# A change to a kernel

A Trainium2 kernel in raw Bass. Each change is traced through the code before it is run; then its result is given, and at the end why.

## The inputs

From the reference program:

~~~python
kernel_name = 'mk_sandwich_d1_jaxref_r4_07a4d1'
_drawn_inputs = setup_inputs
def setup_inputs(seed: int=0):
    np.random.seed(seed)
    _w = jnp.asarray
    def _L0_attn_setup():
        import jax, jax.numpy as jnp
        import numpy as np
        from jax import lax
        BLOCK_LEN = 128
        NEG_INF = -1000000000.0
        key = jax.random.key(seed)
        ks = jax.random.split(key, 8)
        N, L, Dm = (2, 2048, 1024)
        W, H, dh = (256, 16, 64)
        s = lambda fan: 1.0 / np.sqrt(fan)
        return {'inputs': jax.random.normal(ks[0], (N, L, Dm), jnp.float32), 'conv_w': jax.random.normal(ks[1], (3, Dm, 3 * W), jnp.float32) * s(3 * Dm), 'conv_b': jnp.zeros((3 * W,), jnp.float32), 'wq': jax.random.normal(ks[2], (W, H, dh), jnp.float32) * s(W), 'bq': jnp.zeros((H, dh), jnp.float32), 'wk': jax.random.normal(ks[3], (W, H, dh), jnp.float32) * s(W), 'bk': jnp.zeros((H, dh), jnp.float32), 'wv': jax.random.normal(ks[4], (W, H, dh), jnp.float32) * s(W), 'bv': jnp.zeros((H, dh), jnp.float32), 'wo': jax.random.normal(ks[5], (H, dh, W), jnp.float32) * s(H * dh), 'bo': jnp.zeros((W,), jnp.float32), 'proj_w': jax.random.normal(ks[6], (W, Dm), jnp.float32) * s(W), 'proj_b': jnp.zeros((Dm,), jnp.float32)}
    _L0_attn_in = _L0_attn_setup()
    def _L0_ffn_setup():
        import jax, jax.numpy as jnp
        import numpy as np
        LORA_R = 16
        SCALE = 16.0 / np.sqrt(16.0)
        NUM_EXPERTS = 4
        TOP_K = 2
        IN_F = 1024
        OUT_F = 1024
        key = jax.random.key(seed)
        k_x, k_a, k_b, k_r = jax.random.split(key, 4)
        x = jax.random.normal(k_x, (2, 512, IN_F), dtype=jnp.float32)
        A = jax.random.normal(k_a, (NUM_EXPERTS, LORA_R, IN_F), dtype=jnp.float32) * (1.0 / np.sqrt(IN_F))
        B = jax.random.normal(k_b, (NUM_EXPERTS, OUT_F, LORA_R), dtype=jnp.float32) * 0.02
        Wr = jax.random.normal(k_r, (NUM_EXPERTS, IN_F), dtype=jnp.float32) * 0.02
        return {'x': x, 'A': A, 'B': B, 'Wr': Wr}
    _L0_ffn_in = _L0_ffn_setup()
    _d = {'L0_attn_inputs': _L0_attn_in['inputs'], 'L0_attn_conv_w': _L0_attn_in['conv_w'], 'L0_attn_conv_b': _L0_attn_in['conv_b'], 'L0_attn_wq': _L0_attn_in['wq'], 'L0_attn_bq': _L0_attn_in['bq'], 'L0_attn_wk': _L0_attn_in['wk'], 'L0_attn_bk': _L0_attn_in['bk'], 'L0_attn_wv': _L0_attn_in['wv'], 'L0_attn_bv': _L0_attn_in['bv'], 'L0_attn_wo': _L0_attn_in['wo'], 'L0_attn_bo': _L0_attn_in['bo'], 'L0_attn_proj_w': _L0_attn_in['proj_w'], 'L0_attn_proj_b': _L0_attn_in['proj_b'], 'L0_ffn_A': _L0_ffn_in['A'], 'L0_ffn_B': _L0_ffn_in['B'], 'L0_ffn_Wr': _L0_ffn_in['Wr']}
    _x0 = _d['L0_attn_inputs']
    _d['L0_attn_inputs'] = jax.random.normal(jax.random.fold_in(jax.random.key(seed), 1), (4, 512, 1024), dtype=_x0.dtype)
    del _x0
    return _d
def setup_inputs(seed=0):
    import zlib
    import numpy as np
    out = dict(_drawn_inputs(seed))
    spreads = {'L0_attn_conv_b': (0.0, 0.1),
     'L0_attn_bq': (0.0, 0.1),
     'L0_attn_bk': (0.0, 0.1),
     'L0_attn_bv': (0.0, 0.1),
     'L0_attn_bo': (0.0, 0.1),
     'L0_attn_proj_b': (0.0, 0.1)}
    factors = {}
    for name, (base, spread) in spreads.items():
        noise = np.random.default_rng([zlib.crc32(name.encode()), seed]).standard_normal(out[name].shape)
        drawn = base * np.exp(spread * noise) if base else spread * noise
        out[name] = jnp.asarray(drawn.astype(out[name].dtype))
    for name, factor in factors.items():
        out[name] = (out[name] * factor).astype(out[name].dtype)
    return out
~~~

## The kernel

This version passes the check below. Parts that the changes do not touch are left out, as marked.

~~~python
import concourse.bass as bass
from concourse import mybir
from contextlib import ExitStack
F32 = mybir.dt.float32
I32 = mybir.dt.int32
F32R = mybir.dt.float32r
ALU = mybir.AluOpType
ACT = mybir.ActivationFunctionType
AX = mybir.AxisListType
P = 128
NB, L, D = 4, 512, 1024
TB = L // P
KD = D // P
# ... lines 14 to 23 left out
E, R = 4, 16
ER = E * R
# ... lines 26 to 34 left out
HALVES = KD // HALF
SLOTS = FILT * HALVES
ALL = NC * SLOTS
RAW_SLOTS, SPLIT_SLOTS = 4, 7
SUM_LEAD = 1
SUMS = 3
LOW_ON_DVE_FIRST = {1, 2, 5, 8, 11, 12, 15, 19, 20, 21, 23, 25, 29, 35, 36, 37, 40, 42, 46, 47}
LEAD, SLOW_LEAD, KEEP_LEAD = 5, 3, 2
# ... lines 43 to 60 stand in the diff
TURNS = {3: (0, 1), 4: (2, 3), 5: (4, 5), 6: (6,), 7: (7,)}
def slot_order(b, turn):
# ... lines 63 to 67 left out
def side(b):
    if b < 0:
        return {28 + 2 * t: [("load_x", (1, t))] for t in range(TB)}
    plan = {}
# ... lines 72 to 99 left out
CHUNKS = chunk_names()
# ... lines 101 to 111 left out
LOADED = [k for k, name in enumerate(CHUNKS) if not is_summed(name) and not is_whole(k)]
# ... lines 113 to 118 left out
def low_on_dve(k):
# ... lines 120 to 122 left out
    _, b, c, j, half = name
    turn = C_ORDER.index(c)
    return turn * SLOTS + slot_order(b, turn).index((j, half)) in LOW_ON_DVE_FIRST
class Plan:
    def __init__(self):
# ... lines 128 to 130 left out
        self.bank, self.drain = {}, {}
# ... lines 132 to 134 left out
    def put(self, *stage):
        self.stages.append(stage)
        self.known.add(stage)
    def at(self, name):
        return [s[1:] for s in self.stages if s[0] == name]
    def later(self, ticks, step):
        self.pending.append((self.clock + ticks, step))
    def tick(self):
        self.clock += 1
        due = [p for p in self.pending if p[0] <= self.clock]
        self.pending = [p for p in self.pending if p[0] > self.clock]
        for _, step in due:
            step()
# ... lines 148 to 150 left out
    def take(self, use, kind, *freed):
        turns = self.turns[kind]
        n = len(turns)
        turns.append(freed)
        self.bank[use] = kind, n % 2, turns[n - 2] if n >= 2 else None
    def drained(self, use, kind):
        self.drain[use] = self.turns[kind][-2:]
    def load_chunks(self):
# ... lines 159 to 161 left out
        while self.loaded < len(LOADED):
# ... lines 163 to 166 left out
            if n >= RAW_SLOTS and CHUNKS[LOADED[n - RAW_SLOTS]][:2] == ("conv", 0):
                _, _, c, _, half = CHUNKS[LOADED[n - RAW_SLOTS]]
# ... lines 169 to 212 left out
    def conv(self, b, turn, slot):
        c = C_ORDER[turn]
        if slot == 0 and turn == 1:
            self.drained(("conv", b), "stream")
# ... lines 217 to 224 left out
        for kt in range(KW):
# ... lines 226 to 242 left out
    def project_wo(self, b, h):
        if h == 0:
            self.drained(("project_wo", b), "side")
        self.use_chunk("wo", b, h)
        self.put("project_wo", b, h)
    def project_out(self, b, kinds=("side",) * TB):
        for t, kind in enumerate(kinds):
            for n in range(2):
# ... lines 251 to 253 left out
                self.put("project_out", b, t, n)
                self.put("proj_bias", b, t, n)
    def norm2(self, b, t0, n):
        self.std("ln2", b, t0, n)
    def norm3(self, b, t0, n):
        self.std("ln3", b, t0, n)
    def lora_turn(self, b, t):
        for half in range(2):
# ... lines 262 to 270 stand in the diff
    def lora_out(self, b, t0, n, kinds=("side", "turn")):
        for t, kind in zip(range(t0, t0 + n), kinds):
            for j in range(2):
                self.take(("lora_out", b, t, j), kind, "ln4", b, t, j)
        self.put("lora_out", b, t0, n)
        self.std("ln4", b, t0, n)
    def conv_chunks(self, b, a, z):
        plan = side(b - 1)
# ... lines 279 to 283 left out
    def step(self, stage, *args):
        steps = {
            "project_out": self.project_out, "norm2": self.norm2, "norm3": self.norm3, "lora_turn": self.lora_turn,
            "lora_mid": self.lora_mid, "turn_mid": self.turn_mid, "lora_out": self.lora_out,
        }
        if stage in steps:
            steps[stage](*args)
        else:
            self.put(stage, *args)
    def make(self):
        put = self.put
# ... lines 295 to 305 left out
        for kt in range(KD):
# ... lines 307 to 315 left out
            elif kt == 0:
                self.split_chunks(1)
        put("x_hi", 0, KD - 1)
        put("x_lo", 0, KD - 1)
# ... lines 320 to 325 stand in the diff
            done = 0
# ... lines 327 to 341 stand in the diff
                    self.project_wo(b, i - LAG)
                turns, before = TURNS.get(i, ()) if more else (), TURNS.get(i - 1, ()) if more else ()
# ... lines 344 to 386 left out
                if i == 0 and b and more:
                    for t in (TB - 2, TB - 1):
                        put("load_x", b + 1, t)
                if more and i in FILL:
                    self.conv_chunks(b + 1, done, done + FILL[i])
                    done += FILL[i]
            put("finish_wo", b)
# ... lines 394 to 403 stand in the diff
        self.sem, self.count, self.raised = sem, {e: i + 1 for i, e in enumerate(events)}, 0
    def __call__(self, *event):
        return self.sem, self.count[event]
    def __contains__(self, event):
        return event in self.count
    def now(self, *event):
        self.raised += 1
        assert self.count[event] == self.raised, event
        return self.sem, 1
# ... lines 413 to 423 left out
    def wait_ge(self, sem, value):
        if self.seen.get(sem.name, 0) < value:
            self.engine.wait_ge(sem, value)
            self.seen[sem.name] = value
def build(nc, x, conv_w, wq, wk, wv, wo, proj_w, biases, proj_b, aw, b_t, out):
    with ExitStack() as ctx:
        def sb(name, shape, dt=F32):
            return ctx.enter_context(nc.sbuf_tensor(name, shape, dt))
        def sem(name):
            return ctx.enter_context(nc.semaphore(name))
        ident = sb("ident", [P, P])
# ... lines 435 to 440 left out
        aw_sb = sb("aw_sb", [P, KD, ER + E])
# ... lines 442 to 461 left out
        o_lo = sb("o_lo", [P, L], F32R)
        po_hi = sb("po_hi", [P, KW, L], F32R)
        po_lo = sb("po_lo", [P, KW, L], F32R)
        work = [sb(f"work{t}", [P, D]) for t in range(TB)]
        y = [v[:, t, :] for t in range(TB)]
        x3_t = prob_t[:, :, :].rearrange("p g (k n) -> p (g k) n", n=P)
# ... lines 468 to 473 left out
        norms = {}
        for name in ("ln1", "ln2", "ln3", "ln4"):
            norms[name] = (sb(name + "_mv", [P, TB, 2]), sb(name + "_r", [P, TB]), sb(name + "_nmr", [P, TB]))
# ... lines 477 to 483 stand in the diff
        rank = sb("rank", [P, TB, E])
        gtop = sb("gtop", [P, TB])
# ... lines 486 to 492 stand in the diff
        conv_banks = [bank[2:4], bank[0:2]]
        banks_of = {"stream": bank[0:2], "v": bank[2:4], "turn": bank[4:6], "side": bank[6:8]}
        kept_pairs = nc.dram_tensor("kept_pairs", (len(KEPT), P, 2, CHUNK), F32, kind="Internal").ap()
        plan = Plan()
        stages, at = plan.stages, plan.at
# ... lines 498 to 512 left out
        tiles = lambda name: [(b, t) for b, t0, n in at(name) for t in range(t0, t0 + n)]
# ... lines 514 to 516 left out
        chunk_used = Signal(sem("chunk_used"), plan.over)
# ... lines 518 to 522 left out
        proj_part = Signal(sem("proj_part"), [s for s in at("project_out") if s[1] < TB - 1])
        x3_turned = Signal(sem("x3_turned"), tiles_by_half("lora_turn"))
# ... lines 525 to 530 stand in the diff
        split_high = Signal(sem("split_high"), at("split"))
        m12_out = Signal(sem("m12_out"), at("conv_out"))
        c_high = Signal(sem("c_high"), at("conv_split"))
        v_out = Signal(sem("v_out"), at("project_v"))
        q_out = Signal(sem("q_out"), [(b, h) for b, h, j in at("project_qk") if j == 0])
# ... lines 536 to 542 stand in the diff
        moe_done = Signal(sem("moe_done"), tiles("out_shift"))
        lora_high = Signal(sem("lora_high"), [(i,) for i in range(2)])
        stats_done = Signal(sem("stats_done"), [
            e for s in stages for e in {
                "x_stats": lambda b, t: [("ln1", b, t)],
                "proj_bias": lambda b, t, n: [("ln2", b, t, n)],
                "x1_stats": lambda b, t0, n: [("ln3", b, t) for t in range(t0, t0 + n)],
                "lora_out": lambda b, t0, n: [("ln4", b, t, j) for t in range(t0, t0 + n) for j in range(2)],
            }.get(s[0], lambda *a: [])(*s[1:])])
        std_steps = Signal(sem("std_steps"), [s + (i,) for s in at("std") for i in range(3 + 3 * NEWTON_STEPS + (s[0] == "ln4"))])
# ... lines 553 to 566 left out
        rtotal_done = Signal(sem("rtotal_done"), at("normalise"))
        prob_t_full = Signal(sem("prob_t_full"), heads("turn_prob"))
# ... lines 569 to 574 stand in the diff
        shifted = Signal(sem("shifted"), at("gates"))
        mid2_full = Signal(sem("mid2_full"), at("gates"))
        ln4_added = Signal(sem("ln4_added"), [(b, t, j) for b, t in tiles("out_scale") for j in range(2)])
# ... lines 578 to 583 stand in the diff
        split_low_pool = Signal(sem("split_low_pool"), [(k,) for (k,) in at("split") if not low_on_dve(k)])
        m12_summed = Signal(sem("m12_summed"), [s + (i,) for s in at("conv_out") for i in range(2)])
# ... lines 586 to 589 left out
        s_tap1 = [[sem(f"s_tap1_{i}_{h}") for h in range(HALVES)] for i in range(2)]
        s_small, s_lora = sem("s_small"), sem("s_lora")
# ... lines 592 to 595 left out
        for stage, *a in stages:
# ... lines 597 to 606 left out
            elif stage == "load_x":
                work_full.expect(s_work[a[1]], "x", *a)
            elif stage == "load_residual":
                work_full.expect(s_work[a[1]], "residual", *a)
            elif stage == "store":
                for t in (a[1], a[1] + 1):
                    stored.expect(s_out[t], a[0], t)
        x_scaled = lambda b, t: x_scaled_act(b, t) if t < TB // 2 else x_scaled_dve(b, t)
# ... lines 615 to 620 stand in the diff
        proj_done = lambda b, t, n: proj_part(b, t, n) if t < TB - 1 else chunk_used(NUMBER["proj", b, n, KW - 1])
        c_turn = lambda c: C_ORDER.index(c)
        norm_done = lambda norm, b, t: next(std_done(*s[:3]) for s in at("std") if s[:2] == (norm, b) and s[2] <= t < s[2] + s[3])
        mid_ready = lambda b, t: next(mid_t_full(*s) for s in at("turn_mid") if s[0] == b and s[1] <= t < s[1] + s[2])
# ... lines 625 to 631 stand in the diff
            def take(use):
                kind, i, freed = plan.bank[use]
                if freed:
                    w.wait_ge(*bank_free(*freed))
                return banks_of[kind][i]
            def drained(use):
                for freed in plan.drain[use]:
# ... lines 639 to 651 left out
            def turn_x(b, kt):
                w.wait_ge(*ident_steps("full"))
                dst = take(("turn_x", b, kt))
# ... lines 655 to 658 left out
            def set_up():
                w.wait_ge(s_small, 3 * 16)
            def conv(b, turn, slot):
# ... lines 662 to 671 left out
                acc = (outer_bank[:, 0:L2], inner_bank[:, 0:L2], m2_bank[:, L2:L], m3_bank[:, L2:L])[j]
# ... lines 673 to 680 left out
            def project_v(b, n, t):
                if n == 0 and t == 0:
                    w.wait_ge(*conv_added(b, NC - 2))
                acc = take(("project_v", b, n, t))
# ... lines 685 to 694 left out
            def project_qk(b, h, j):
# ... lines 696 to 698 left out
                acc = take(("project_qk", b, h, j))
# ... lines 700 to 721 left out
            def turn_prob(b, h):
                for g in range(2):
                    dst = take(("turn_prob", b, h, g))
# ... lines 725 to 728 left out
            def attend(b, h):
                acc = take(("attend", b, h))
# ... lines 731 to 747 left out
            def project_out(b, t, n):
                acc = take(("project_out", b, t, n))
                toks = slice(t * P, (t + 1) * P)
                for kt in range(KW):
                    k, wh, wl = use_chunk("proj", b, n, kt)
                    w.wait_ge(*po_low_done(b, kt))
                    ins = mm3(acc[:, :], po_hi[:, kt, toks], po_lo[:, kt, toks], wh[:, :], wl[:, :], kt == 0, kt == KW - 1)
                    if t == TB - 1:
                        ins.then_inc(*chunk_used.now(k))
# ... lines 757 to 775 stand in the diff
                for i in range(n):
                    ins = pe.transpose(dst[:, i * P:(i + 1) * P], mid2[:, t0 + i, :].bitcast(F32), ident[:, :])
                ins.then_inc(*mid_turned.now(b, t0, n))
            def lora_out(b, t0, n):
                w.wait_ge(*mid_ready(b, t0))
                w.wait_ge(*lora_low(1))
                for t in range(t0, t0 + n):
                    for j in range(2):
                        acc = take(("lora_out", b, t, j))
                        cols = slice(j * 512, (j + 1) * 512)
                        pe.matmul(acc[:, :], mid_t[:, t, :], lora_b[0][:, cols], start=True, stop=False)
                        pe.matmul(acc[:, :], mid_t[:, t, :], lora_b[1][:, cols], start=False, stop=True).then_inc(*delta.now(b, t, j))
# ... lines 788 to 794 stand in the diff
                    run[stage](*args)
        def scalar_program(act):
            w = Waits(act)
            def scale_row(norm, b, t, dst, src):
                _, rr, nmr = norms[norm]
                w.wait_ge(*norm_done(norm, b, t))
                return act.activation(dst, src, ACT.Identity, bias=nmr[:, t:t + 1], scale=rr[:, t:t + 1])
            def scale_x(b, t):
                if t < TB // 2:
                    scale_row("ln1", b, t, work[t][:, :], work[t][:, :]).then_inc(*x_scaled_act.now(b, t))
            def small_on_act():
                w.wait_ge(s_small, 3 * 16)
            def copy_x(b, kt):
                w.wait_ge(*x_turned(b, kt))
                if b or kt >= 2:
                    w.wait_ge(*filt_pool(*back(KD, b, kt, 2)))
                    w.wait_ge(*filt_dve(*back(KD, b, kt, 2)))
                dst = banks_of["turn"][plan.bank["turn_x", b, kt][1]]
                act.activation(xt[kt % 2][:, 1:L + 1], dst[:, :], ACT.Copy).then_inc(*xt_full.now(b, kt))
# ... lines 814 to 846 left out
            def conv_split(b, turn):
# ... lines 848 to 850 left out
                elif b:
                    w.wait_ge(*v_full(b - 1, 1, TB - 1))
                w.wait_ge(*conv_added(b, turn))
                act.activation(c_hi[:, c, :], conv_out, ACT.Copy).then_inc(*c_high.now(b, turn))
            def project_v(b, n, t):
# ... lines 856 to 862 stand in the diff
                    kind, i, _ = plan.bank["project_qk", b, h, j]
                    w.wait_ge(*qk_done(b, h, 0))
                    if h:
                        w.wait_ge(*scored(b, h - 1, 1))
                    act.activation(q_t[:, :], banks_of[kind][i][:, :], ACT.Identity, bias=head_bias(0, h)).then_inc(*q_out.now(b, h))
# ... lines 868 to 874 left out
            def attend(b, h):
                kind, i, _ = plan.bank["attend", b, h]
# ... lines 877 to 879 left out
                act.activation(o_hi[:, :], banks_of[kind][i][:, :], ACT.Identity, bias=head_bias(2, h)).then_inc(*o_high.now(b, h))
            def finish_wo(b):
# ... lines 882 to 890 stand in the diff
                    w.wait_ge(*x3_turned(b, t, half))
                    if t:
                        w.wait_ge(*mid_done(b, t - 1))
                    act.activation(x3_t[:, half * 4:(half + 1) * 4, :], banks_of[kind][i][:, :].rearrange("p (k n) -> p k n", n=P),
                                   ACT.Copy).then_inc(*x3_t_full.now(b, t, half))
            def gates(b, t0, n):
# ... lines 897 to 899 left out
            def turn_mid(b, t0, n):
                kind, i, _ = plan.bank["turn_mid", b, t0]
                w.wait_ge(*mid_turned(b, t0, n))
                act.activation(mid_t[:, t0:t0 + n, :], banks_of[kind][i][:, 0:n * P].rearrange("p (t n) -> p t n", n=P),
                               ACT.Copy).then_inc(*mid_t_full.now(b, t0, n))
            def out_shift(b, t0, n):
                _, _, nmr = norms["ln4"]
                for t in range(t0, t0 + n):
                    w.wait_ge(*ln4_added(b, t, 1))
                    act.activation(work[t][:, :], work[t][:, :], ACT.Identity, bias=nmr[:, t:t + 1]).then_inc(*moe_done.now(b, t))
            def store(b, t0, n):
                for t in range(t0, t0 + n):
                    w.wait_ge(*moe_done(b, t))
                    act.dma_start(out[b * TB + t], work[t][:, :]).then_inc(s_out[t], 16)
# ... lines 914 to 917 left out
                act.dma_start(kept_pairs[KEPT_AT[weights_of(CHUNKS[k])], :, :, 0:n], w_pair[i][:, :, 0:n].bitcast(F32)).then_inc(s_kept[i], 16)
            run = {
# ... lines 920 to 926 stand in the diff
                    run[stage](*args)
        def vector_program(dve):
            w = Waits(dve)
            def std(norm, b, t0, n):
                mv, rr, nmr = norms[norm]
                ts = slice(t0, t0 + n)
                r, h, u = rr[:, ts], varh[:, ts], newton[:, ts]
                step = [0]
# ... lines 935 to 961 left out
            def x_stats(b, t):
                w.wait_ge(*work_full("x", b, t))
                both_halves(t, work[t]).then_inc(*stats_done.now("ln1", b, t))
            def scale_x(b, t):
                if t >= TB // 2:
                    _, rr, nmr = norms["ln1"]
                    w.wait_ge(*norm_done("ln1", b, t))
                    dve.tensor_scalar(work[t][:, :], work[t][:, :], rr[:, t:t + 1], nmr[:, t:t + 1],
                                      ALU.mult, ALU.add).then_inc(*x_scaled_dve.now(b, t))
            def filter_x(b, kt):
# ... lines 972 to 975 left out
                if b and (b > 1 or kt):
                    w.wait_ge(*f_low(*back(KD, b, kt, 1)))
                elif b or kt >= 2:
                    w.wait_ge(*f_low(*back(KD, b, kt, 2)))
# ... lines 980 to 985 left out
            def sum_(k):
                _, b, c, j, half = CHUNKS[k]
                cols = slice(half * CHUNK, (half + 1) * CHUNK)
                src = raw_of(k)
                if j == 3:
# ... lines 991 to 996 left out
                    dve.tensor_tensor(outer[:, cols], raw_of(first)[:, :], src[:, :], ALU.add).then_inc(*outer_full.now(c, half))
                elif j in (1, 2):
# ... lines 999 to 1004 left out
                    dve.tensor_tensor(src, outer[:, cols], tap1[c_turn(c) % 2][:, cols],
                                      ALU.add if j == 1 else ALU.subtract).then_inc(*sum_full.now(k))
# ... lines 1007 to 1017 left out
            def set_up():
                w.wait_ge(s_small, 3 * 16)
                w.wait_ge(*mask_steps("full"))
                w.wait_ge(*before_steps(E - 1))
            def conv_add(b, turn):
# ... lines 1023 to 1028 left out
                w.wait_ge(s_small, 3 * 16)
                w.wait_ge(*m12_summed(b, turn, 0))
                dve.scalar_tensor_tensor(out=conv_out[:, 0:L:2], in0=outer_bank[:, 0:L2], scalar=conv_bias(c),
                                         in1=m12_sums[:, 0, :], op0=ALU.add, op1=ALU.add).then_inc(*even_out.now(b, turn))
                w.wait_ge(*m12_summed(b, turn, 1))
                dve.scalar_tensor_tensor(out=conv_out[:, 1:L:2], in0=m12_sums[:, 1, :], scalar=conv_bias(c),
                                         in1=m3_bank[:, L2:L], op0=ALU.add, op1=ALU.subtract).then_inc(*conv_added.now(b, turn))
# ... lines 1036 to 1039 left out
            def project_qk(b, h, j):
                if j:
                    kind, i, _ = plan.bank["project_qk", b, h, j]
# ... lines 1043 to 1045 left out
                    dve.tensor_scalar(k_t[:, :], banks_of[kind][i][:, :], head_bias(1, h), None, ALU.add).then_inc(*k_out.now(b, h))
            def scores(b, h):
                for g in range(2):
# ... lines 1049 to 1056 left out
                    dve.tensor_scalar(ntop[:, g, :], top[:, g, :], -QK_SCALE, None, ALU.mult).then_inc(*ntop_done.now(b, h, g))
# ... lines 1058 to 1060 left out
            def turn_prob(b, h):
                for g in range(2):
                    kind, i, _ = plan.bank["turn_prob", b, h, g]
# ... lines 1064 to 1066 left out
                    dve.tensor_copy(prob_t[:, g, :], banks_of[kind][i][:, :]).then_inc(*prob_t_full.now(b, h, g))
            def attend(b, h):
                kind, i, _ = plan.bank["attend", b, h]
                w.wait_ge(*o_high(b, h))
                dve.scalar_tensor_tensor(out=o_lo[:, :], in0=banks_of[kind][i][:, :], scalar=head_bias(2, h), in1=o_hi[:, :].bitcast(F32),
                                         op0=ALU.add, op1=ALU.subtract).then_inc(*o_low_done.now(b, h))
            def finish_wo(b):
                for m in range(KW):
                    w.wait_ge(*po_high(b, m))
                    dve.scalar_tensor_tensor(out=po_lo[:, m, :], in0=wo_banks[m][:, :], scalar=out_bias(m), in1=po_hi[:, m, :].bitcast(F32),
                                             op0=ALU.add, op1=ALU.subtract).then_inc(*po_low_done.now(b, m))
            def proj_bias(b, t, n):
                kind, i, _ = plan.bank["project_out", b, t, n]
# ... lines 1080 to 1082 left out
                dve.tensor_tensor(half, banks_of[kind][i][:, :], projb[:, n * 512:(n + 1) * 512], ALU.add).then_inc(*attn_out.now(b, t, n))
                w.wait_ge(*attn_out(b, t, n))
                dve.bn_stats(stats[:, t, n, :], half).then_inc(*stats_done.now("ln2", b, t, n))
            def add_norm2(b, t0, n):
                _, rr, _ = norms["ln2"]
                w.wait_ge(*norm_done("ln2", b, t0))
                for t in range(t0, t0 + n):
                    w.wait_ge(*work_full("residual", b, t))
                    dve.scalar_tensor_tensor(out=work[t][:, :], in0=y[t], scalar=rr[:, t:t + 1], in1=work[t][:, :],
                                             op0=ALU.mult, op1=ALU.add).then_inc(*x1_done.now(b, t))
            def x1_stats(b, t0, n):
# ... lines 1094 to 1107 stand in the diff
                own = logits[:, ts, :].rearrange("p t (i o) -> p t i o", o=1).broadcast_to(wide)
                other = logits[:, ts, :].rearrange("p t (o j) -> p t o j", o=1).broadcast_to(wide)
                spread = lambda a, m: a[:, ts].rearrange("p (t o) -> p t o", o=1).broadcast_to([P, n, m])
                step = [0]
                def link(ins):
                    event = (b, t0, n, step[0])
                    ins.then_inc(*gate_steps.now(*event))
                    w.wait_ge(*gate_steps(*event))
                    step[0] += 1
                for t in range(t0, t0 + n):
                    w.wait_ge(*logits_out(b, t))
                link(dve.tensor_reduce(gtop[:, ts], logits[:, ts, :], AX.X, ALU.max))
                dve.tensor_tensor(gexp[:, ts, :], logits[:, ts, :], spread(gtop, E), ALU.subtract).then_inc(*shifted.now(b, t0, n))
# ... lines 1121 to 1138 left out
            def lora_out(b, t0, n):
                for t in range(t0, t0 + n):
                    for j in range(2):
                        kind, i, _ = plan.bank["lora_out", b, t, j]
                        w.wait_ge(*delta(b, t, j))
                        dve.bn_stats(stats[:, t, j, :], banks_of[kind][i][:, :]).then_inc(*stats_done.now("ln4", b, t, j))
            def out_scale(b, t0, n):
                _, rr, _ = norms["ln4"]
                w.wait_ge(*norm_done("ln4", b, t0))
                for t in range(t0, t0 + n):
                    for j in range(2):
                        kind, i, _ = plan.bank["lora_out", b, t, j]
                        half = work[t][:, j * 512:(j + 1) * 512]
                        dve.scalar_tensor_tensor(out=half, in0=banks_of[kind][i][:, :], scalar=rr[:, t:t + 1], in1=half,
                                                 op0=ALU.mult, op1=ALU.add).then_inc(*ln4_added.now(b, t, j))
            run = {
                "std": std, "x_stats": x_stats, "scale_x": scale_x, "filter_x": filter_x, "x_lo": x_lo, "sum": sum_, "split": split,
# ... lines 1156 to 1162 stand in the diff
                    run[stage](*args)
        def gpsimd_program(pool):
            w = Waits(pool)
            def constants():
                pool.memset(ident[:, :], 0.0).then_inc(*ident_steps.now("zero"))
                pool.memset(mask[:, :], 0.0).then_inc(*mask_steps.now("zero"))
                w.wait_ge(*ident_steps("zero"))
                pool.affine_select(out=ident[:, :], in_=ident[:, :], compare_op=ALU.not_equal, fill=1.0,
                                   base=0, pattern=[[-1, P]], channel_multiplier=1).then_inc(*ident_steps.now("full"))
# ... lines 1172 to 1177 stand in the diff
                pool.memset(before[:, :, :, :], 0.0).then_inc(*before_steps.now(0))
                w.wait_ge(*before_steps(0))
                for i in range(1, E):
                    pool.memset(before[:, :, i, 0:i], 1.0).then_inc(*before_steps.now(i))
            def filter_x(b, kt):
# ... lines 1183 to 1186 left out
                if b and (b > 1 or kt):
                    w.wait_ge(*f_low(*back(KD, b, kt, 1)))
                elif b or kt >= 2:
                    w.wait_ge(*f_low(*back(KD, b, kt, 2)))
                pool.tensor_tensor(buf[:, 0, :], d[0], d[2], ALU.subtract)
                pool.tensor_tensor(buf[:, 1, :], d[1], d[2], ALU.add).then_inc(*filt_pool.now(b, kt))
# ... lines 1193 to 1204 left out
            def normalise(b, h, g):
                w.wait_ge(*rtotal_done(b, h, g))
                pool.tensor_tensor(prob[:, g, :, :], prob[:, g, :, :],
                                   rtotal[:, g, :].rearrange("p (t o) -> p t o", o=1).broadcast_to([P, TB, P]),
                                   ALU.mult).then_inc(*prob_full.now(b, h, g))
# ... lines 1210 to 1215 left out
        def sync_program(sp):
# ... lines 1217 to 1229 left out
            def load(k):
# ... lines 1231 to 1233 left out
                if n >= RAW_SLOTS:
# ... lines 1235 to 1237 left out
                    if CHUNKS[earlier][:2] == ("conv", 0):
                        _, _, c, j, half = CHUNKS[earlier]
                        w.wait_ge(*outer_full(c, half))
                by_tile = slot[:, :].rearrange("p (k n) -> p k n", k=HALF)
                if name[0] == "conv":
                    _, b, c, j, half = name
# ... lines 1244 to 1247 left out
                elif name[0] == "v":
                    _, b, half, kt = name
                    sp.dma_start(slot[:, :], wv[kt * P:(kt + 1) * P, half * 512:(half + 1) * 512]).then_inc(full, 16)
                elif name[0] == "proj":
                    _, b, half, kt = name
# ... lines 1253 to 1265 left out
            def load_x(b, t):
# ... lines 1267 to 1325 left out
~~~

## The check

Each version is built for the chip and then run in the instruction-level simulator with its race detector on. The run must end, and the outputs must be finite and agree with the reference within bounds. A version can fail by a data race, a semaphore race, a deadlock, NaN or inf, wrong values, a read of memory that it has not written, or a refusal by the build. The simulator fills memory that was never written with NaN and refuses most reads of bytes that still belong to an earlier tile.

## Change 1, to the kernel above

~~~diff
--- before.py
+++ after.py
@@ -43,18 +43,19 @@
 LAG = 3
 SIDE = [
     (9, "project_out", ("side", "turn") * 2), (10, "norm2", 0, TB), (12, "add_norm2", 0, 1), (13, "add_norm2", 1, 1),
-    (14, "add_norm2", 2, 1), (15, "add_norm2", 3, 1), (16, "x1_stats", 0, 1), (17, "x1_stats", 1, 1), (18, "x1_stats", 2, 1),
-    (19, "x1_stats", 3, 1), (20, "norm3", 0, TB), (23, "scale3", 0, 2), (24, "scale3", 2, 2),
-    (26, "lora_turn", 0), (28, "lora_mid", 0), (28, "lora_turn", 1), (30, "lora_mid", 1), (30, "lora_turn", 2),
-    (32, "lora_mid", 2), (32, "lora_turn", 3), (34, "lora_mid", 3), (35, "gates", 0, TB), (38, "turn_mid", 0, TB),
-    (39, "lora_out", 0, 2), (43, "out_scale", 0, 2), (44, "lora_out", 2, 2), (44, "out_shift", 0, 2), (45, "store", 0, 2),
+    (14, "add_norm2", 2, 1), (15, "add_norm2", 3, 1), (16, "x1_stats", 0, 1), (16, "lora_turn", 0), (17, "x1_stats", 1, 1),
+    (18, "x1_stats", 2, 1), (18, "lora_mid", 0), (18, "lora_turn", 1), (19, "x1_stats", 3, 1), (20, "norm3", 0, TB),
+    (20, "lora_mid", 1), (20, "lora_turn", 2), (22, "mid_out", 0), (22, "mid_out", 1), (22, "lora_mid", 2), (22, "lora_turn", 3),
+    (24, "lora_mid", 3), (25, "mid_out", 2), (25, "mid_out", 3), (26, "gates", 0, TB), (29, "turn_mid", 0, TB),
+    (30, "lora_out", 0, 2), (34, "out_scale", 0, 2), (35, "lora_out", 2, 2), (35, "out_shift", 0, 2), (36, "store", 0, 2),
+    (39, "out_scale", 2, 2), (40, "out_shift", 2, 2), (41, "store", 2, 2),
 ]
 TAIL = [
-    ("project_out", ("side", "side", "stream", "stream")), ("norm2", 0, 2), ("add_norm2", 0, 2), ("x1_stats", 0, 2), ("norm3", 0, 2),
-    ("norm2", 2, 2), ("scale3", 0, 2), ("add_norm2", 2, 2), ("lora_turn", 0), ("lora_mid", 0), ("tick",), ("x1_stats", 2, 2),
-    ("norm3", 2, 2), ("lora_turn", 1), ("lora_mid", 1), ("tick",), ("scale3", 2, 2), ("gates", 0, 2), ("lora_turn", 2),
-    ("lora_mid", 2), ("tick",), ("lora_turn", 3), ("lora_mid", 3), ("tick",), ("turn_mid", 0, 2), ("gates", 2, 2),
-    ("lora_out", 0, 2, ("side", "v")), ("turn_mid", 2, 2), ("lora_out", 2, 2, ("stream", "turn")),
+    ("project_out", ("side", "side", "stream", "stream")), ("norm2", 0, TB), ("add_norm2", 0, 1), ("lora_turn", 0),
+    ("add_norm2", 1, 1), ("lora_mid", 0), ("lora_turn", 1), ("x1_stats", 0, 1), ("add_norm2", 2, 1), ("lora_mid", 1), ("lora_turn", 2),
+    ("x1_stats", 1, 1), ("add_norm2", 3, 1), ("lora_mid", 2), ("lora_turn", 3), ("x1_stats", 2, 1), ("x1_stats", 3, 1),
+    ("lora_mid", 3), ("norm3", 0, TB), ("mid_out", 0), ("mid_out", 1), ("mid_out", 2), ("mid_out", 3), ("gates", 0, TB),
+    ("turn_mid", 0, TB), ("lora_out", 0, 4, ("v", "v", "stream", "stream")),
     ("out_scale", 0, 2), ("out_shift", 0, 2), ("store", 0, 2), ("out_scale", 2, 2), ("out_shift", 2, 2), ("store", 2, 2),
 ]
 FILL = {HP: 2, HP + 1: 3, HP + 2: 3}
@@ -262,9 +263,9 @@
             self.take(("lora_turn", b, t, half), "turn", "x3_t", b, t, half)
         self.put("lora_turn", b, t)
     def lora_mid(self, b, t):
-        self.take(("lora_mid", b, t), "side", "logits", b, t)
+        if t % 2 == 0:
+            self.take(("lora_mid", b, t), "side", "logits", b, t + 1)
         self.put("lora_mid", b, t)
-        self.later(1, lambda: self.put("mid_out", b, t))
     def turn_mid(self, b, t0, n):
         self.take(("turn_mid", b, t0), "turn", "mid_t", b, t0, n)
         self.put("turn_mid", b, t0, n)
@@ -320,6 +321,8 @@
         done = HALF - 1
         put("lora_weights")
         put("set_up")
+        self.take(("aw_sum",), "turn", "aw_sum")
+        put("aw_sum")
         for b in range(NB):
             more = b + 1 < NB
             self.conv_chunks(b, done, ALL)
@@ -327,15 +330,9 @@
             for t in range(TB):
                 self.tick()
                 self.project_v(b, 0, t)
-                if b and t == 0:
-                    put("out_scale", b - 1, 2, 2)
-                    if more:
-                        put("load_x", b + 1, 0)
-                        put("load_x", b + 1, 1)
-                elif b and t == 1:
-                    put("out_shift", b - 1, 2, 2)
-                elif b and t == 2:
-                    put("store", b - 1, 2, 2)
+                if b and t == 0 and more:
+                    put("load_x", b + 1, 0)
+                    put("load_x", b + 1, 1)
             self.settle()
             for i in range(HP + LAG):
                 if i >= LAG:
@@ -394,10 +391,7 @@
             for t in range(TB):
                 put("load_residual", b, t)
         for stage, *args in TAIL:
-            if stage == "tick":
-                self.tick()
-            else:
-                self.step(stage, NB - 1, *args)
+            self.step(stage, NB - 1, *args)
         self.settle()
 class Signal:
     def __init__(self, sem, events):
@@ -477,7 +471,6 @@
         stats = sb("stats", [P, TB, 2, nc.vector.BN_STATS_DIM])
         varh = sb("varh", [P, TB])
         newton = sb("newton", [P, TB])
-        logits = sb("logits", [P, TB, E])
         above = sb("above", [P, TB, E, E])
         tied = sb("tied", [P, TB, E, E])
         before = sb("before", [P, TB, E, E])
@@ -486,7 +479,10 @@
         gexp = sb("gexp", [P, TB, E])
         gate = sb("gate", [P, TB, E])
         gsum = sb("gsum", [P, TB])
-        mid = sb("mid", [P, TB, ER])
+        lora_in = sb("lora_in", [P, TB, ER + E])
+        mid, logits = lora_in[:, :, 0:ER], lora_in[:, :, ER:ER + E]
+        aw_sum = sb("aw_sum", [P, ER + E])
+        aw_shift = sb("aw_shift", [P, TB, ER + E])
         mid2, mid_t = (tile[:, :].rearrange("p (t n) -> p t n", t=TB) for tile in (o_lo, o_hi))
         bank = [ctx.enter_context(nc.psum_tensor(f"bank{i}", [P, 512], F32)) for i in range(8)]
         score_banks, wo_banks = bank[2:4], bank[6:8]
@@ -525,6 +521,7 @@
         mid_done = Signal(sem("mid_done"), at("lora_mid"))
         mid_turned = Signal(sem("mid_turned"), at("turn_mid"))
         delta = Signal(sem("delta"), [(b, t, j) for b, t in tiles("lora_out") for j in range(2)])
+        aw_sum_done = Signal(sem("aw_sum_done"), at("aw_sum"))
         x_scaled_act = Signal(sem("x_scaled_act"), [s for s in at("scale_x") if s[1] < TB // 2])
         xt_full = Signal(sem("xt_full"), at("copy_x"))
         f_high = Signal(sem("f_high"), at("x_hi"))
@@ -536,7 +533,6 @@
         exp_done = Signal(sem("exp_done"), [s[:3] for s in at("exp") if s[3] == 1])
         o_high = Signal(sem("o_high"), at("attend"))
         po_high = Signal(sem("po_high"), [(b, m) for (b,) in at("finish_wo") for m in range(KW)])
-        ln3_done = Signal(sem("ln3_done"), tiles("scale3"))
         x3_t_full = Signal(sem("x3_t_full"), tiles_by_half("lora_turn"))
         gexp_done = Signal(sem("gexp_done"), at("gates"))
         mid_t_full = Signal(sem("mid_t_full"), at("turn_mid"))
@@ -569,6 +565,8 @@
         o_low_done = Signal(sem("o_low_done"), at("attend"))
         po_low_done = Signal(sem("po_low_done"), [(b, m) for (b,) in at("finish_wo") for m in range(KW)])
         attn_out = Signal(sem("attn_out"), at("proj_bias"))
+        aw_summed = Signal(sem("aw_summed"), at("aw_sum"))
+        shift_ready = Signal(sem("shift_ready"), at("mid_out"))
         x1_done = Signal(sem("x1_done"), tiles("add_norm2"))
         logits_out = Signal(sem("logits_out"), at("mid_out"))
         gate_steps = Signal(sem("gate_steps"), [s + (i,) for s in at("gates") for i in range(11)])
@@ -578,6 +576,7 @@
         lora_low = Signal(sem("lora_low"), [(i,) for i in range(2)])
         ident_steps = Signal(sem("ident_steps"), [("zero",), ("full",)])
         mask_steps = Signal(sem("mask_steps"), [("zero",), ("full",)])
+        ones_done = Signal(sem("ones_done"), at("constants"))
         pad_done = Signal(sem("pad_done"), [(i, col) for i in range(2) for col in (0, L + 1)])
         before_steps = Signal(sem("before_steps"), [(i,) for i in range(E)])
         filt_pool = Signal(sem("filt_pool"), at("filter_x"))
@@ -615,6 +614,8 @@
         split_low = lambda k: split_low_dve(k) if low_on_dve(k) else split_low_pool(k)
         raw_ready = lambda k: sum_full(k) if k in SUMMED else raw_full(k)
         conv_done = lambda b, turn: chunk_used(NUMBER["conv", b, C_ORDER[turn], J_ORDER[-1], HALVES - 1])
+        mid_place = lambda b, t: (*plan.bank["lora_mid", b, t - t % 2][:2], t % 2 * 256)
+        ones = o_lo[:, 0:P].bitcast(F32)
         v_full = lambda b, n, t: v_part(b, n, t) if t < TB - 1 else chunk_used(NUMBER["v", b, n, KW - 1])
         qk_done = lambda b, h, j: chunk_used(NUMBER["qk", b, h]) if j else q_part(b, h)
         wo_done = lambda b, h: chunk_used(NUMBER["wo", b, h])
@@ -625,7 +626,7 @@
         def bank_free(kind, *event):
             return {
                 "xt": xt_full, "v_out": v_out, "q_out": q_out, "k_out": k_out, "prob_t": prob_t_full, "o_low": o_low_done,
-                "attn_out": attn_out, "x3_t": x3_t_full, "logits": logits_out, "mid_t": mid_t_full, "ln4": ln4_added,
+                "attn_out": attn_out, "x3_t": x3_t_full, "logits": logits_out, "mid_t": mid_t_full, "ln4": ln4_added, "aw_sum": aw_summed,
             }[kind](*event)
         def tensor_program(pe):
             w = Waits(pe)
@@ -757,19 +758,29 @@
                 if t < TB - 1:
                     ins.then_inc(*proj_part.now(b, t, n))
             def lora_turn(b, t):
-                w.wait_ge(*ln3_done(b, t))
+                w.wait_ge(*x1_done(b, t))
                 for half in range(2):
                     dst = take(("lora_turn", b, t, half))
                     for i in range(4):
                         kt = half * 4 + i
-                        ins = pe.transpose(dst[:, i * P:(i + 1) * P], y[t][:, kt * P:(kt + 1) * P], ident[:, :])
+                        ins = pe.transpose(dst[:, i * P:(i + 1) * P], work[t][:, kt * P:(kt + 1) * P], ident[:, :])
                     ins.then_inc(*x3_turned.now(b, t, half))
             def lora_mid(b, t):
-                acc = take(("lora_mid", b, t))
+                if t % 2 == 0:
+                    take(("lora_mid", b, t))
+                kind, i, col = mid_place(b, t)
+                acc = banks_of[kind][i][:, col:col + ER + E]
                 for kt in range(KD):
                     w.wait_ge(*x3_t_full(b, t, kt // 4))
-                    ins = pe.matmul(acc[:, 0:ER + E], x3_t[:, kt, :], aw_sb[:, kt, :], start=kt == 0, stop=kt == KD - 1)
+                    ins = pe.matmul(acc, x3_t[:, kt, :], aw_sb[:, kt, :], start=kt == 0, stop=kt == KD - 1)
                 ins.then_inc(*mid_done.now(b, t))
+            def sum_aw():
+                acc = take(("aw_sum",))
+                w.wait_ge(s_small, 3 * 16)
+                w.wait_ge(*ones_done())
+                for kt in range(KD):
+                    ins = pe.matmul(acc[:, 0:ER + E], ones, aw_sb[:, kt, :], start=kt == 0, stop=kt == KD - 1)
+                ins.then_inc(*aw_sum_done.now())
             def turn_mid(b, t0, n):
                 dst = take(("turn_mid", b, t0))
                 w.wait_ge(*mid2_full(b, t0, n))
@@ -788,7 +799,7 @@
             run = {
                 "turn_x": turn_x, "set_up": set_up, "conv": conv, "project_v": project_v, "project_qk": project_qk, "scores": scores,
                 "turn_prob": turn_prob, "attend": attend, "project_wo": project_wo, "project_out": project_out,
-                "lora_turn": lora_turn, "lora_mid": lora_mid, "turn_mid": turn_mid, "lora_out": lora_out,
+                "lora_turn": lora_turn, "lora_mid": lora_mid, "turn_mid": turn_mid, "lora_out": lora_out, "aw_sum": sum_aw,
             }
             for stage, *args in stages:
                 if stage in run:
@@ -856,7 +867,7 @@
                 kind, i, _ = plan.bank["project_v", b, n, t]
                 w.wait_ge(*v_full(b, n, t))
                 if b:
-                    w.wait_ge(*x3_turned(b - 1, t, 1))
+                    w.wait_ge(*x1_done(b - 1, t))
                 act.activation(v[:, t, n * 512:(n + 1) * 512], banks_of[kind][i][:, :], ACT.Copy).then_inc(*v_out.now(b, n, t))
             def project_qk(b, h, j):
                 if j == 0:
@@ -882,9 +893,6 @@
                 for m in range(KW):
                     w.wait_ge(*wo_done(b, HP - 1))
                     act.activation(po_hi[:, m, :], wo_banks[m][:, :], ACT.Identity, bias=out_bias(m)).then_inc(*po_high.now(b, m))
-            def scale3(b, t0, n):
-                for t in range(t0, t0 + n):
-                    scale_row("ln3", b, t, y[t], work[t][:, :]).then_inc(*ln3_done.now(b, t))
             def lora_turn(b, t):
                 for half in range(2):
                     kind, i, _ = plan.bank["lora_turn", b, t, half]
@@ -920,7 +928,7 @@
                 "scale_x": scale_x, "small_on_act": small_on_act, "copy_x": copy_x, "x_hi": x_hi, "split": split,
                 "lora_weights": lora_weights, "conv_out": conv_out_, "conv_split": conv_split, "project_v": project_v,
                 "project_qk": project_qk, "exp": exp, "attend": attend, "finish_wo": finish_wo, "keep": keep, "store": store,
-                "scale3": scale3, "lora_turn": lora_turn, "gates": gates, "turn_mid": turn_mid, "out_shift": out_shift,
+                "lora_turn": lora_turn, "gates": gates, "turn_mid": turn_mid, "out_shift": out_shift,
             }
             for stage, *args in stages:
                 if stage in run:
@@ -1094,14 +1102,22 @@
                 for t in range(t0, t0 + n):
                     w.wait_ge(*x1_done(b, t))
                     both_halves(t, work[t]).then_inc(*stats_done.now("ln3", b, t))
+            def sum_aw():
+                kind, i, _ = plan.bank["aw_sum",]
+                w.wait_ge(*aw_sum_done())
+                dve.tensor_copy(aw_sum[:, :], banks_of[kind][i][:, 0:ER + E]).then_inc(*aw_summed.now())
             def mid_out(b, t):
-                kind, n, _ = plan.bank["lora_mid", b, t]
-                acc = banks_of[kind][n]
-                w.wait_ge(*mid_done(b, t))
+                kind, i, col = mid_place(b, t)
+                _, rr, nmr = norms["ln3"]
+                w.wait_ge(*norm_done("ln3", b, t))
+                w.wait_ge(*aw_summed())
                 if b:
                     w.wait_ge(*mid2_full(b - 1, 0, TB))
-                dve.tensor_copy(mid[:, t, :], acc[:, 0:ER])
-                dve.tensor_copy(logits[:, t, :], acc[:, ER:ER + E]).then_inc(*logits_out.now(b, t))
+                dve.tensor_scalar(aw_shift[:, t, :], aw_sum[:, :], nmr[:, t:t + 1], None, ALU.mult).then_inc(*shift_ready.now(b, t))
+                w.wait_ge(*mid_done(b, t - t % 2 + 1))
+                w.wait_ge(*shift_ready(b, t))
+                dve.scalar_tensor_tensor(out=lora_in[:, t, :], in0=banks_of[kind][i][:, col:col + ER + E], scalar=rr[:, t:t + 1],
+                                         in1=aw_shift[:, t, :], op0=ALU.mult, op1=ALU.add).then_inc(*logits_out.now(b, t))
             def gates(b, t0, n):
                 ts = slice(t0, t0 + n)
                 wide = [P, n, E, E]
@@ -1156,7 +1172,7 @@
                 "lora_weights": lora_weights, "set_up": set_up, "conv_add": conv_add, "conv_split": conv_split,
                 "project_qk": project_qk, "scores": scores, "normalise": normalise, "turn_prob": turn_prob, "attend": attend,
                 "finish_wo": finish_wo, "proj_bias": proj_bias, "add_norm2": add_norm2, "x1_stats": x1_stats, "mid_out": mid_out,
-                "gates": gates, "lora_out": lora_out, "out_scale": out_scale,
+                "gates": gates, "lora_out": lora_out, "out_scale": out_scale, "aw_sum": sum_aw,
             }
             for stage, *args in stages:
                 if stage in run:
@@ -1172,6 +1188,7 @@
                 w.wait_ge(*mask_steps("zero"))
                 pool.affine_select(out=mask[:, :], in_=mask[:, :], compare_op=ALU.is_ge, fill=NEG_INF,
                                    base=0, pattern=[[-1, P]], channel_multiplier=1).then_inc(*mask_steps.now("full"))
+                pool.memset(ones, 1.0).then_inc(*ones_done.now())
                 for i in range(2):
                     for col in (0, L + 1):
                         pool.memset(xt[i][:, col:col + 1], 0.0).then_inc(*pad_done.now(i, col))
~~~

### Trace

1. The diff in order.
   - `SIDE`: stages move; `mid_out` becomes an explicit entry; `scale3` goes; the second half's `out_scale`/`out_shift`/`store` move to 39 to 41.
   - `TAIL`: reordered; one `("lora_out", 0, 4, ("v", "v", "stream", "stream"))` replaces two calls of two tiles.
   - `Plan.lora_mid`: one "side" bank per pair of tiles.
   - `make`: an `aw_sum` stage on a "turn" bank; the stages of `b - 1` inside `project_v` and the `tick` branch go.
   - Buffers: `lora_in`, with `mid` and `logits` as views; `aw_sum`, `aw_shift`.
   - Semaphores: `aw_sum_done`, `aw_summed`, `shift_ready`, `ones_done` arrive; `ln3_done` goes.
   - Helpers: `mid_place`, and `ones` over `o_lo`; `bank_free` gains "aw_sum".
   - PE: `lora_turn` transposes `work[t]`; `lora_mid` uses columns 0 or 256; `sum_aw` is new.
   - ACT: `project_v` waits on `x1_done`; `scale3` goes.
   - DVE: `sum_aw` and the new `mid_out`. Pool: the memset of `ones`.

2. Algebra. The old path computed `(x1*rr + nmr) @ aw`. The new one gives `rr*(x1 @ aw) + nmr*colsum(aw)`. With `ones` [128,128] stationary and eight `aw_sb[:, kt, :]` moving, every output partition holds the column sum over 1024 rows. `lora_in = acc*rr + aw_shift` matches the old value up to rounding.

3. Who writes `ones`? Pool does `pool.memset(ones, 1.0)` and raises `ones_done`. PE waits on it and on `s_small` before the matmuls. `o_lo` is next overwritten by DVE, which has already waited on `aw_sum_done` in its own `sum_aw`. That alias closes. The load of `aw_sb` stands in left-out lines; 48 on `s_small` is the wait that `set_up` uses too.

4. PSUM pairing in `lora_mid`. Tile 0 writes columns 0:80 and tile 1 writes 256:336 of one bank. Does tile 1's `start` damage tile 0? The Trainium skill's page "PSUM — Partial Sum Buffer" says `first_mm` clears bits and leaves data, and tile 0's group is already complete, so its values remain. Could DVE read the bank during tile 1's matmuls? `w.wait_ge(*mid_done(b, t - t % 2 + 1))` makes both reads wait for the odd tile, which rules out a collision. The bank is released by `logits_out(b, t + 1)`, after both reads.

5. x3_t reuse. For t=0, PE turns, ACT copies two halves, PE does `lora_mid` 0. For t=1, ACT waits `mid_done(b, 0)`. Both lists put `lora_mid` t ahead of `lora_turn` t+1 (positions 18, 20, 22), so PE never sits behind its own later work. `mid_out` 0 at 22 needs `mid_done(b, 1)`, raised by `lora_mid` 1 at 20; `mid_out` 2 at 25 needs `lora_mid` 3 at 24. No cycle there.

6. Moved reads of `work[t]` and `v`. `lora_turn` waits `x1_done(b, t)`, and `add_norm2` t stands earlier in both lists. `out_scale` overwrites `work[t]` only after `ln4` statistics that depend on `delta`, issued by PE after the transposes. `y[t]` now has its last reader in `add_norm2`, so `x1_done(b - 1, t)` protects ACT's new write of `v[:, t, :]`.

7. `mid_out` on DVE. `aw_shift[:, t, :]` is written with `shift_ready`, waited before the `scalar_tensor_tensor` reads it. `aw_sum` is waited through `aw_summed`, and `nmr`, `rr` through `norm_done`. One operand of the last instruction is in PSUM and the other tensor in SBUF, with fp32 output to SBUF. For b>0, `mid2_full(b - 1, 0, TB)` covers the earlier batch's reads of `lora_in`. `mid` and `logits` have a row step of 80 elements; the printed views of `logits` split axes and merge none. The views of `mid` in `gates` are left out.

8. `SIDE` bank use. `lora_out` 0,2 at 30 takes side, side for tile 0 and turn, turn for tile 1. At 35 tile 2 takes side again and is freed by `ln4_added(b, 0, j)`; `out_scale` 0,2 stands at 34, earlier on DVE. For tile 3 the turn banks are freed by `ln4_added(b, 1, j)`, also at 34. This schedule runs.

9. Now the tail, b=3: `lora_out(3, 0, 4, ("v", "v", "stream", "stream"))`. Is each kind's pair of banks enough for its tiles? `for t, kind in zip(range(t0, t0 + n), kinds)` with `for j in range(2)` calls `take` twice per tile. Let the "v" list have n entries first.
   - t=0, j=0: entry n. t=0, j=1: entry n+1. Both banks, 2 and 3, are in use.
   - t=1, j=0: entry n+2, and `turns[n - 2]` in `take` is entry n, `("ln4", 3, 0, 0)`.
   - t=1, j=1: released by `("ln4", 3, 0, 1)`.
   - t=2 and t=3 repeat this on "stream", t=3 released by `("ln4", 3, 2, j)`.

10. What does PE do at t=1? Its `take` runs `w.wait_ge(*bank_free(*freed))`, so it waits for `ln4_added(3, 0, 0)`. Events are eight per batch in order, so the value is 3*8 + 1 = 25. Nothing before the tail raises it beyond 24, so neither `seen` nor an old count satisfies the wait.

11. Who raises 25? Only DVE's `out_scale(3, 0, 2)`. In the stage list it follows `lora_out(3, 0, 4)`. DVE's `lora_out` loops t=0..3 and waits `delta(b, t, j)` for each before `bn_stats`. It passes t=0, then waits for `delta(3, 1, 0)` = 27. PE raises that only with the matmul behind the wait of step 10. PE waits for DVE and DVE waits for PE.

12. Could another stage break the cycle? Each engine program walks `stages` in order, and `self.put("lora_out", b, t0, n)` is a single stage. `out_scale` also needs `norm_done("ln4", 3, 0)`, which follows all four tiles' statistics. The old tail gave every tile its own kind: side, v, stream, turn. Tail `project_out` repeats kinds without trouble, because `proj_bias` frees each bank by `attn_out` straight after its own half.

13. Remaining places. SBUF grows by 1280 + 320 + 1280 - 1088 = 1792 bytes per partition, and the semaphores by three; neither total can be formed from the printed lines. The early `aw_sum` bank is released by `aw_summed`, raised by DVE's copy early in its list, and closes.

14. Ranking. Batches 0 to 2 should run through, since their `SIDE` bank turns resolve. In the last batch the two-bank "v" kind serves two tiles whose release needs statistics of all four. That cycle is fixed in program order and met on every schedule. The forecast is a deadlock in the tail `lora_out`, with PE at `ln4_added` 25 and DVE at `delta` 27.

Verdict before the run: it deadlocks (chance of passing: 3 in 100).

### Result

The version deadlocked.

~~~text
DeadlockException: Deadlock detected!
simulate(): machine quiescent with 37 timeline(s) still parked — deadlock:
  core 0 I-11114: parked on SemWait { wait: SyncWait { sync_type: semaphore, id: 175, ant_name: Some("s_out0"), wait_mode: sem_ge_imm, wait_value: Some(64), wait_reg: None }, receive_overhead_ns: 0 }
  core 0 I-11130: parked on SemWait { wait: SyncWait { sync_type: semaphore, id: 96, ant_name: Some("barrier_Pool_Activation_PE_DVE_SP_gather"), wait_mode: sem_ge_imm, wait_value: Some(4), wait_reg: None }, receive_overhead_ns: 8 }
  core 0 I-5538: parked on SemWait { wait: SyncWait { sync_type: semaphore, id: 156, ant_name: Some("ln4_added"), wait_mode: sem_ge_imm, wait_value: Some(25), wait_reg: None }, receive_overhead_ns: 29 }
  core 0 I-7142: parked on SemWait { wait: SyncWait { sync_type: semaphore, id: 156, ant_name: Some("ln4_added"), wait_mode: sem_ge_imm, wait_value: Some(26), wait_reg: None }, receive_overhead_ns: 8 }
  core 0 I-7144: park
~~~

## Trying a fix

Steps 9 to 12 found this fault. I-5538 at `ln4_added` 25 is PE's `take` for `("lora_out", 3, 1, 0)`; I-7142 at 26 fits ACT's `out_shift` of tile 0. The `s_out0` wait for 64 needs the last store. The message is cut before any `delta` wait shows.

~~~diff
--- before.py
+++ after.py
@@ -56,5 +56,5 @@
     ("x1_stats", 1, 1), ("add_norm2", 3, 1), ("lora_mid", 2), ("lora_turn", 3), ("x1_stats", 2, 1), ("x1_stats", 3, 1),
     ("lora_mid", 3), ("norm3", 0, TB), ("mid_out", 0), ("mid_out", 1), ("mid_out", 2), ("mid_out", 3), ("gates", 0, TB),
-    ("turn_mid", 0, TB), ("lora_out", 0, 4, ("v", "v", "stream", "stream")),
+    ("turn_mid", 0, TB), ("lora_out", 0, 4, ("side", "v", "stream", "turn")),
     ("out_scale", 0, 2), ("out_shift", 0, 2), ("store", 0, 2), ("out_scale", 2, 2), ("out_shift", 2, 2), ("store", 2, 2),
 ]
~~~

Eight accumulators now take eight different banks, so no tail `take` waits for `ln4_added`. The side banks wait for `logits_out(3, 1)` and `logits_out(3, 3)`, the turn banks for `x3_t_full(3, 3, 1)` and `mid_t_full(3, 0, TB)`; all are raised by earlier stages. No buffer or semaphore is added. The remaining risk is a value or race fault that the deadlock hid, above all in the paired bank of `lora_mid` or in left-out reads. Chance of passing: 87 in 100.

The patched version passed the check.

The run confirms the cure in the simulator, not on a chip: no deadlock, and the values and races that the forecast feared pass. The patch keeps the single four-tile stage. It does not single out the paired bank of `lora_mid`. The sentence "no tail `take` waits for `ln4_added`" is too wide: it holds for the takes of the tail `lora_out`. In the printed lines the last takes of "side" before the tail `project_out` are those of `lora_out` 2,2 of batch 2, whose releases `ln4_added` 21 and 22 are raised by `out_scale` 2,2 of batch 2, well before the tail. The uses of the banks of "side" and "v" by the heads of batch 3 stand partly in left-out lines; for them only the passed check speaks. One reading is corrected: "needs the last store" should name `("store", 0, 2)` of batch 3, since `s_out0` counts tile 0 and `("store", 2, 2)` is the last store stage.

## Why change 1 failed

The signal that releases a bank must not depend, through waits or through an engine's program order, on work that stands behind the wait for that signal. The rule comes from the code: `take` and each engine's in-order walk of `stages`. Before the change, two calls of two tiles gave each tile its own kind. A chip would hang too: the semaphore wait cannot be met, which the Trainium skill's page "Debugging Trainium Hangs" lists as a cause of hangs.

The trace in hindsight. The forecast was right. Steps 9 to 11 decided it, and their 25 and 27 recount correctly. Three steps use a wrong width: E = 4 and ER = 64, so `ER + E` is 68. Step 4, "columns 0:80" and "256:336": they are 0:68 and 256:324. Step 7, "a row step of 80 elements": it is 68. Step 13, "1280 + 320 + 1280 - 1088 = 1792 bytes": it is 1088 + 272 + 1088 - 1088 = 1360. None touches the finding. Steps 3 and 7 left the load of `aw_sb` and part of `gates` open as left-out lines; the patched version keeps both and passed, so the check raised nothing there.

To carry over. When stages are merged so that several tiles take PSUM banks in one stage, count the takes per kind against its two banks, and check that no release needed inside the stage depends, through waits or program order, on work that stands behind the wait for it. A raise that comes after the stage on an engine that waits for nothing in the stage does not close such a cycle by itself.
